# Cross-attention phase start-up: filler matmuls in the first trip, reordered parameter loads on the scalar queue, and the value-bias split moved into the pool loop

A Trainium2 kernel in raw Bass, reviewed for correctness before it was run.

## The reference

~~~python
import numpy as np
import jax
import jax.numpy as jnp
def _softmax(x, axis=-1):
    return jax.nn.softmax(x, axis=axis)
def _gelu(x):
    return jax.nn.gelu(x, approximate=True)
def _silu(x):
    return jax.nn.silu(x)
def _sigmoid(x):
    return jax.nn.sigmoid(x)
def _layernorm(x, axis=-1, eps=1e-05):
    m = jnp.mean(x, axis=axis, keepdims=True)
    v = jnp.var(x, axis=axis, keepdims=True)
    return (x - m) / jnp.sqrt(v + eps)
def _scatter_add(tgt, idx, src, axis=0):
    return tgt.at[idx].add(src)
def _segment_sum(src, seg, n):
    return jax.ops.segment_sum(src, seg, n)
kernel_name = 'mk_decoder_postln_d1_seqx_r4_360cb6'
def setup_inputs(seed: int=0):
    np.random.seed(seed)
    _w = jnp.asarray
    def _rec_inputs():
        import jax
        import jax.numpy as jnp
        _rk = jax.random.key(seed)
        x = -0.0002928 + 1 * jax.random.normal(jax.random.fold_in(_rk, 1), (16, 256, 512), jnp.float32)
        _lenS = 256 - jax.random.randint(jax.random.fold_in(_rk, 7), (16,), 0, max(1, 256 // 4) + 1, jnp.int32)
        _lenS2 = 256 - jax.random.randint(jax.random.fold_in(_rk, 8), (16,), 0, max(1, 256 // 4) + 1, jnp.int32)
        _ctx_2048P = jax.random.normal(jax.random.fold_in(_rk, 11), (16, 16, 512), jnp.float32)
        _ctx_2048c = jax.random.dirichlet(jax.random.fold_in(_rk, 511), 0.3 * jnp.ones((16,), jnp.float32), (16, 256))
        _ctx_2048t = jnp.einsum('bsk,bkd->bsd', _ctx_2048c, _ctx_2048P)
        _ctx_2048t = _ctx_2048t * jax.lax.rsqrt(jnp.mean(jnp.square(_ctx_2048t)) + 1e-12) * 0.953939
        ctx_2048 = -1.39393e-06 + 0.999914 * (_ctx_2048t + 0.3 * jax.random.normal(jax.random.fold_in(_rk, 611), (16, 256, 512), jnp.float32))
        _validS = jnp.arange(256)[None, :] < _lenS[:, None]
        _validS2 = jnp.arange(256)[None, :] < _lenS2[:, None]
        _causal = jnp.tril(jnp.ones((256, 256), dtype=bool))
        mask_Bx1x2048_fk1 = jnp.where(jnp.ones((16, 1, 512), dtype=bool), 1.0, 0.0).astype(jnp.float32)
        return (x, ctx_2048, mask_Bx1x2048_fk1)
    x, ctx_2048, mask_Bx1x2048_fk1 = _rec_inputs()
    def _L0_attn_setup():
        import jax, jax.numpy as jnp
        import numpy as np
        B, L, H, DI, N, R, K = (1, 256, 512, 1024, 16, 128, 4)
        def _silu(v):
            return v * jax.nn.sigmoid(v)
        key = jax.random.key(seed)
        ks = jax.random.split(key, 12)
        s = 0.02
        x = jax.random.normal(ks[0], (B, L, H), jnp.float32)
        W_in_states = jax.random.normal(ks[1], (DI, H), jnp.float32) * s
        W_in_gates = jax.random.normal(ks[2], (DI, H), jnp.float32) * s
        conv_w = jax.random.normal(ks[3], (DI, K), jnp.float32) * 0.2
        conv_b = jax.random.normal(ks[4], (DI,), jnp.float32) * 0.02
        W_dt = jax.random.normal(ks[5], (R, DI), jnp.float32) * s
        W_b = jax.random.normal(ks[6], (N, DI), jnp.float32) * s
        W_c = jax.random.normal(ks[7], (N, DI), jnp.float32) * s
        W_dtproj = jax.random.normal(ks[8], (DI, R), jnp.float32) * 0.1
        b_dtproj = jax.random.uniform(ks[9], (DI,), jnp.float32, minval=-5.0, maxval=-3.0)
        A_log = jnp.log(jnp.broadcast_to(jnp.arange(1, N + 1, dtype=jnp.float32), (DI, N)))
        D = jnp.ones((DI,), jnp.float32)
        W_out = jax.random.normal(ks[10], (H, DI), jnp.float32) * s
        return {'x': x, 'W_in_states': W_in_states, 'W_in_gates': W_in_gates, 'conv_w': conv_w, 'conv_b': conv_b, 'W_dt': W_dt, 'W_b': W_b, 'W_c': W_c, 'W_dtproj': W_dtproj, 'b_dtproj': b_dtproj, 'A_log': A_log, 'D': D, 'W_out': W_out}
    _L0_attn_all = _L0_attn_setup()
    _L0_attn_in = {k: v for k, v in _L0_attn_all.items() if k in ('W_in_states', 'W_in_gates', 'conv_w', 'conv_b', 'W_dt', 'W_b', 'W_c', 'W_dtproj', 'b_dtproj', 'A_log', 'D', 'W_out')}
    del _L0_attn_all
    def _L0_xattn_setup():
        import math
        import jax, jax.numpy as jnp
        import numpy as np
        SIZE = 256
        HEADS = 16
        HEAD_DIM = SIZE // HEADS
        B, T, S = (2, 512, 512)
        NEG = 1000000.0
        key = jax.random.key(seed)
        ks = jax.random.split(key, 10)
        target = jax.random.normal(ks[0], (B, SIZE, T), dtype=jnp.float32)
        source = jax.random.normal(ks[1], (B, SIZE, S), dtype=jnp.float32)
        target_mask = (jax.random.uniform(ks[2], (B, 1, T)) > 0.1).astype(jnp.float32)
        source_mask = (jax.random.uniform(ks[3], (B, 1, S)) > 0.1).astype(jnp.float32)
        scale = 1.0 / math.sqrt(SIZE)
        Wq = jax.random.normal(ks[4], (SIZE, SIZE), dtype=jnp.float32) * scale
        Wk = jax.random.normal(ks[5], (SIZE, SIZE), dtype=jnp.float32) * scale
        Wv = jax.random.normal(ks[6], (SIZE, SIZE), dtype=jnp.float32) * scale
        bq = jax.random.normal(ks[7], (SIZE,), dtype=jnp.float32) * 0.01
        bk = jax.random.normal(ks[8], (SIZE,), dtype=jnp.float32) * 0.01
        bv = jax.random.normal(ks[9], (SIZE,), dtype=jnp.float32) * 0.01
        return {'target': target, 'source': source, 'target_mask': target_mask, 'source_mask': source_mask, 'Wq': Wq, 'bq': bq, 'Wk': Wk, 'bk': bk, 'Wv': Wv, 'bv': bv}
    _L0_xattn_all = _L0_xattn_setup()
    _L0_xattn_in = {k: v for k, v in _L0_xattn_all.items() if k in ('Wq', 'bq', 'Wk', 'bk', 'Wv', 'bv')}
    del _L0_xattn_all
    def _L0_ffn_setup():
        import jax, jax.numpy as jnp
        import numpy as np
        EPS = 1e-05
        def _quant_weight(w):
            scale = jnp.clip(jnp.mean(jnp.abs(w)), EPS, None)
            wq = jnp.clip(jnp.round(w / scale), -1.0, 1.0) * scale
            return w + jax.lax.stop_gradient(wq - w)
        def _quant_act(x):
            scale = 127.0 / jnp.clip(jnp.max(jnp.abs(x), axis=-1, keepdims=True), EPS, None)
            xq = jnp.clip(jnp.round(x * scale), -128.0, 127.0) / scale
            return x + jax.lax.stop_gradient(xq - x)
        def bitlinear(x, w):
            return jnp.einsum('btc,oc->bto', _quant_act(x), _quant_weight(w))
        key = jax.random.key(seed)
        k1, k2, k3 = jax.random.split(key, 3)
        B, T, C, F = (2, 1024, 512, 2048)
        x = jax.random.normal(k1, (B, T, C), dtype=jnp.float32)
        w_gate_up = jax.random.normal(k2, (2 * F, C), dtype=jnp.float32) * 0.02
        w_down = jax.random.normal(k3, (C, F), dtype=jnp.float32) * 0.02
        return {'x': x, 'w_gate_up': w_gate_up, 'w_down': w_down}
    _L0_ffn_all = _L0_ffn_setup()
    _L0_ffn_in = {k: v for k, v in _L0_ffn_all.items() if k in ('w_gate_up', 'w_down')}
    del _L0_ffn_all
    return {'x': x, 'ctx_2048': ctx_2048, 'mask_Bx1x2048_fk1': mask_Bx1x2048_fk1, 'L0_attn_W_in_states': _L0_attn_in['W_in_states'], 'L0_attn_W_in_gates': _L0_attn_in['W_in_gates'], 'L0_attn_conv_w': _L0_attn_in['conv_w'], 'L0_attn_conv_b': _L0_attn_in['conv_b'], 'L0_attn_W_dt': _L0_attn_in['W_dt'], 'L0_attn_W_b': _L0_attn_in['W_b'], 'L0_attn_W_c': _L0_attn_in['W_c'], 'L0_attn_W_dtproj': _L0_attn_in['W_dtproj'], 'L0_attn_b_dtproj': _L0_attn_in['b_dtproj'], 'L0_attn_A_log': _L0_attn_in['A_log'], 'L0_attn_D': _L0_attn_in['D'], 'L0_attn_W_out': _L0_attn_in['W_out'], 'L0_xattn_Wq': _L0_xattn_in['Wq'], 'L0_xattn_bq': _L0_xattn_in['bq'], 'L0_xattn_Wk': _L0_xattn_in['Wk'], 'L0_xattn_bk': _L0_xattn_in['bk'], 'L0_xattn_Wv': _L0_xattn_in['Wv'], 'L0_xattn_bv': _L0_xattn_in['bv'], 'L0_ffn_w_gate_up': _L0_ffn_in['w_gate_up'], 'L0_ffn_w_down': _L0_ffn_in['w_down']}
def reference(x, ctx_2048, mask_Bx1x2048_fk1, L0_attn_W_in_states, L0_attn_W_in_gates, L0_attn_conv_w, L0_attn_conv_b, L0_attn_W_dt, L0_attn_W_b, L0_attn_W_c, L0_attn_W_dtproj, L0_attn_b_dtproj, L0_attn_A_log, L0_attn_D, L0_attn_W_out, L0_xattn_Wq, L0_xattn_bq, L0_xattn_Wk, L0_xattn_bk, L0_xattn_Wv, L0_xattn_bv, L0_ffn_w_gate_up, L0_ffn_w_down):
    import jax
    import jax.numpy as jnp
    def _L0_attn_ref(x, W_in_states, W_in_gates, conv_w, conv_b, W_dt, W_b, W_c, W_dtproj, b_dtproj, A_log, D, W_out):
        import jax, jax.numpy as jnp
        import numpy as np
        B, L, H, DI, N, R, K = (1, 256, 512, 1024, 16, 128, 4)
        def _silu(v):
            return v * jax.nn.sigmoid(v)
        b, l, _ = x.shape
        hs = jnp.einsum('blh,dh->bdl', x, W_in_states)
        gate = jnp.einsum('blh,dh->bdl', x, W_in_gates)
        k = conv_w.shape[-1]
        xpad = jnp.pad(hs, ((0, 0), (0, 0), (k - 1, 0)))
        conv = sum((conv_w[None, :, j, None] * xpad[:, :, j:j + l] for j in range(k)))
        conv = conv + conv_b[None, :, None]
        hs = _silu(conv)
        hst = hs.transpose(0, 2, 1)
        time_step = jnp.einsum('bld,rd->blr', hst, W_dt)
        dt = jax.nn.softplus(time_step @ W_dtproj.T + b_dtproj)
        Bm = jnp.einsum('bld,nd->bln', hst, W_b)
        Cm = jnp.einsum('bld,nd->bln', hst, W_c)
        A = -jnp.exp(A_log)
        dt_bdl = dt.transpose(0, 2, 1)
        dA = jnp.exp(A[None, :, None, :] * dt_bdl[:, :, :, None])
        dBu = dt_bdl[:, :, :, None] * Bm[:, None, :, :] * hs[:, :, :, None]
        dA_l = dA.transpose(2, 0, 1, 3)
        dBu_l = dBu.transpose(2, 0, 1, 3)
        def step(s, inp):
            a, bu = inp
            s = a * s + bu
            return (s, s)
        init = jnp.zeros((b, hs.shape[1], A_log.shape[1]), hs.dtype)
        _, h = jax.lax.scan(step, init, (dA_l, dBu_l))
        y = jnp.einsum('lbdn,bln->bdl', h, Cm)
        y = y + hs * D[None, :, None]
        y = y * _silu(gate)
        out = jnp.einsum('bdl,od->blo', y, W_out)
        return out
    def _L0_xattn_ref(target, source, target_mask, source_mask, Wq, bq, Wk, bk, Wv, bv):
        import math
        import jax, jax.numpy as jnp
        import numpy as np
        SIZE = 256
        HEADS = 16
        HEAD_DIM = SIZE // HEADS
        B, T, S = (2, 512, 512)
        NEG = 1000000.0
        b, _, t = target.shape
        s = source.shape[-1]
        q = jnp.einsum('oc,bct->bot', Wq, target) + bq[None, :, None]
        k = jnp.einsum('oc,bcs->bos', Wk, source) + bk[None, :, None]
        v = jnp.einsum('oc,bcs->bos', Wv, source) + bv[None, :, None]
        q = q.reshape(b, HEADS, HEAD_DIM, t)
        k = k.reshape(b, HEADS, HEAD_DIM, s)
        v = v.reshape(b, HEADS, HEAD_DIM, s)
        dot = jnp.einsum('bhdt,bhds->bhts', q, k) / math.sqrt(HEAD_DIM)
        mask = target_mask[:, :, :, None] * source_mask[:, :, None, :]
        dot = mask * dot - (1.0 - mask) * NEG
        amap = jax.nn.softmax(dot, axis=-1) * mask
        out = jnp.einsum('bhts,bhds->bhdt', amap, v)
        return out.reshape(b, HEADS * HEAD_DIM, t)
    def _L0_ffn_ref(x, w_gate_up, w_down):
        import jax, jax.numpy as jnp
        import numpy as np
        EPS = 1e-05
        def _quant_weight(w):
            scale = jnp.clip(jnp.mean(jnp.abs(w)), EPS, None)
            wq = jnp.clip(jnp.round(w / scale), -1.0, 1.0) * scale
            return w + jax.lax.stop_gradient(wq - w)
        def _quant_act(x):
            scale = 127.0 / jnp.clip(jnp.max(jnp.abs(x), axis=-1, keepdims=True), EPS, None)
            xq = jnp.clip(jnp.round(x * scale), -128.0, 127.0) / scale
            return x + jax.lax.stop_gradient(xq - x)
        def bitlinear(x, w):
            return jnp.einsum('btc,oc->bto', _quant_act(x), _quant_weight(w))
        h = bitlinear(x, w_gate_up)
        a, b = jnp.split(h, 2, axis=-1)
        h = jax.nn.silu(a) * b
        return bitlinear(h, w_down)
    x = _layernorm(x + _L0_attn_ref(x, L0_attn_W_in_states, L0_attn_W_in_gates, L0_attn_conv_w, L0_attn_conv_b, L0_attn_W_dt, L0_attn_W_b, L0_attn_W_c, L0_attn_W_dtproj, L0_attn_b_dtproj, L0_attn_A_log, L0_attn_D, L0_attn_W_out), axis=-1)
    x = _layernorm(x + _L0_xattn_ref(x, ctx_2048, mask_Bx1x2048_fk1, mask_Bx1x2048_fk1, L0_xattn_Wq, L0_xattn_bq, L0_xattn_Wk, L0_xattn_bk, L0_xattn_Wv, L0_xattn_bv), axis=-1)
    x = _layernorm(x + _L0_ffn_ref(x, L0_ffn_w_gate_up, L0_ffn_w_down), axis=-1)
    return x
_drawn_inputs = setup_inputs
def setup_inputs(seed=0):
    import zlib
    import numpy as np
    out = dict(_drawn_inputs(seed))
    spreads = {'L0_attn_D': (1.0, 0.6)}
    factors = {'L0_attn_W_in_states': 3.875,
     'L0_attn_W_in_gates': 3.717,
     'L0_attn_conv_w': 3.768,
     'L0_attn_conv_b': 8.0,
     'L0_attn_W_dt': 8.0,
     'L0_attn_W_b': 8.0,
     'L0_attn_W_c': 8.0,
     'L0_attn_W_dtproj': 8.0,
     'L0_attn_b_dtproj': 8.0,
     'L0_attn_A_log': 8.0,
     'L0_attn_W_out': 3.657,
     'L0_xattn_bv': 8.0}
    for name, (base, spread) in spreads.items():
        noise = np.random.default_rng([zlib.crc32(name.encode()), seed]).standard_normal(out[name].shape)
        drawn = base * np.exp(spread * noise) if base else spread * noise
        out[name] = jnp.asarray(drawn.astype(out[name].dtype))
    for name, factor in factors.items():
        out[name] = (out[name] * factor).astype(out[name].dtype)
    return out
~~~

## The kernel before

This version passed the check below.

Parts that the change does not touch are left out, as marked.

~~~python
from contextlib import ExitStack
import concourse.bass as bass
from concourse import mybir
F32 = mybir.dt.float32
BF16 = mybir.dt.bfloat16
F32R = mybir.dt.float32r
ALU = mybir.AluOpType
ACT = mybir.ActivationFunctionType
AX = mybir.AxisListType
P = 128
BATCH, SEQ, HID = 16, 256, 512
HK = HID // P
SEQT = SEQ // P
INNER, STATES, RANK, TAPS = 1024, 16, 128, 4
DT = INNER // P
NS = 4
CPT = STATES // NS
CHUNK = NS * SEQ
STEPS = DT * CPT
GRP = 2
GROUPS = DT // GRP
RATE_MIN, STOP = 1e-19, 1e22
FF = 2048
GU_COLS = HK * 2 * FF // BATCH
DN_COLS = FF // P * HID // BATCH
PIECE = GU_COLS + DN_COLS
PART = 512
W_PARTS = PIECE // PART
EPS = 1e-5
C_TAP, C_CONVB, C_BDT, C_D, C_ALOG = 0, TAPS, TAPS + 1, TAPS + 2, TAPS + 3
CHAN = TAPS + 3 + STATES
PRODUCTS = {"s": HK, "c": TAPS, "g": HK, "l": 2 * DT, "d": GRP, "t": GRP * SEQT, "o": DT}
COST = {"s": 1, "c": 1, "g": 2, "l": 1, "d": 1, "t": 0.25, "o": 2}
PER = {"s": DT, "c": DT, "g": 4, "l": 1, "d": GROUPS, "t": GROUPS, "o": SEQT}
LONG = [("s", 0, 1), ("s", 1, 1), ("c", 0, 1), ("s", 2, 1), ("g", 0, 1), ("c", 1, 1), ("s", 3, 1), ("c", 2, 1),
        ("c", 3, 1), ("s", 4, 1), ("s", 5, 1), ("c", 4, 1), ("s", 6, 1), ("c", 5, 1), ("s", 7, 1), ("c", 6, 1),
        ("c", 7, 1), ("g", 1, 1), ("l", 0, 1), ("g", 2, 1), ("o", 0, -1), ("g", 3, 1), ("o", 1, -1)]
SHORT = [(0, "d", 1, 0), (3, "t", 3, -1), (6, "d", 2, 0), (11, "t", 0, 0), (12, "d", 3, 0), (18, "t", 1, 0),
         (23, "d", 0, 1), (26, "t", 2, 0)]
LATE_GATES = (2, 3)
LAST_OUT = {4: ((-1, 0, 0, 4),), 5: ((-1, 0, 4, 8),), 8: ((-1, 1, 0, 4),), 9: ((-1, 1, 4, 8),),
            14: ((0, 1, 0, 2),), 18: ((0, 0, 0, 2),), 20: ((0, 0, 2, 4), (0, 1, 2, 4)), 30: ((0, 0, 4, 6), (0, 1, 4, 6))}
LAST_ADD = {7: 0, 11: 1}
ROWS_AT = {("k", 0): (9, 10), ("k", 1): (11, 12), ("q", 0): (13, 14), ("q", 1): (15, 16)}
NORM_AT, NORM_POW, NORM_END = 6, 12, 10
CAST_AT = {"k": 15, "q": 19}
REST_AT = {"k": 18, "q": 21}
AHEAD = [i for _, k, i, off in SHORT if k == "d" and off == 1]
FRONT = [("s", t, 1) for t in range(DT)] + [("l", 0, 1)] + [("d", j, 1) for j in AHEAD] + [("g", i, 1) for i in range(4)]
LAG = {"s": 2, "c": 2, "g": 2, "l": 3, "d": 2, "t": 2, "o": 1}
SKIP_COST = 0.5
IN_PARTS = 4
BUS = 4
BANKS = 4
PROJ = 7 - BANKS
HALVES = 2
HALF = CHUNK // HALVES
def bank_of_half(k, half):
    return (HALVES * k + half) % BANKS
BACK = BANKS // HALVES
assert STEPS % BACK == 0
POOL_STEPS = (0, 4, 6, 10, 14, 16, 20, 22, 25, 28)
DVE_STEPS = [k for k in range(STEPS) if k not in POOL_STEPS]
POOL_AT, SUM_AT = 3, 2
BU_OF = [(k % BUS,) for k in range(STEPS)]
# ... lines 66 to 91 left out
UNITS, PARTS = plan()
ENDS = {u: k for k, row in enumerate(PARTS) for u, lo, hi in row if hi == PRODUCTS[UNITS[u][0]]}
def ended(kind, index):
    return next(ENDS[u] for u, (k, i, _) in enumerate(UNITS) if (k, i) == (kind, index))
SILU_U = ended("c", DT - 1) + LAG["c"]
SILU_G = ended("g", 3) + LAG["g"]
SP_AT = [ended("d", j) + LAG["d"] for j in range(GROUPS)]
SOFT = 2
W_AT = (11, 19, 23)
FINISH_LATE = True
# ... lines 102 to 104 left out
def state_space_phase(nc, xT, x, w_in, w_bc, w_dt, w_dtproj, w_out, chan, ident, w_ffn, bc_scratch, w_scales, x1,
                      ctxt, mask, wq, wk, chan_qk, stack_d, mask_d, x1n_d):
    with ExitStack() as ctx:
        def sb(name, shape, dt=F32):
            return ctx.enter_context(nc.sbuf_tensor(name, shape, dt))
        def sem(name):
            return ctx.enter_context(nc.semaphore(name))
# ... lines 112 to 142 left out
        own_w = win_sb.ap().rearrange("p k s c -> p (k s c)")
        def in_w(first, count):
            return own_w[:, first:first + count]
        a_wk, a_wq = [in_w(i * HID, HID).rearrange("p (k o) -> p k o", k=SEQT) for i in range(2)]
# ... lines 147 to 158 left out
        def ps(name, shape):
            return ctx.enter_context(nc.psum_tensor(name, shape, F32))
# ... lines 161 to 270 left out
        def _(sp):
            def at(a, first):
                return a.rearrange("b s h -> (b s h)")[bass.ds(first * SEQ * HID, SEQ * HID)]
            def load_xT(f):
# ... lines 275 to 293 left out
            for dst, src in ((chan_sb, chan), (id_sb, ident)):
                sp.dma_start(dst.ap(), src).then_inc(params, 16)
            sp.dma_start(mk, mask).then_inc(mk_in, 16)
            for part in range(IN_PARTS):
# ... lines 298 to 368 left out
        def _(pe):
            pe.wait_ge(params, 2 * 16)
            def unit(bank, kind, i, f, par, lo, hi):
                n, proj = PRODUCTS[kind], proj_banks[:, bank]
# ... lines 373 to 446 left out
            def front():
# ... lines 448 to 462 left out
                pe.wait_ge(wout_in, 16)
            def last_units(b, par, k, first):
                for pos, lo, hi in PARTS[k]:
                    kind, i, off = UNITS[pos]
                    if kind != "o" and active(b + off):
                        if first[0] is None:
                            first[0] = unit_before(pos, b)
                        pe.wait_ge(ev[first[0][0]], first[0][1])
                        unit(0, kind, i, b + off, par if off == 0 else 1 - par, lo, hi)
                        first[0] = kind, seq(kind, b + off, i)
# ... lines 473 to 533 left out
        def _(act):
            act.preload_act_table_set("silu_and_others")
            act.wait_ge(params, 2 * 16)
            act.wait_ge(set_up, 1)
            def rates():
# ... lines 539 to 579 left out
            def decays(b, k):
# ... lines 581 to 584 left out
                for half in range(HALVES):
# ... lines 586 to 590 left out
                    for i in range(NS // HALVES):
                        n, bank, first = half * NS // HALVES + i, bank_of_half(k, half), i * SEQ
                        a = act.activation(states[:, bank, first:first + SEQ], dt[:, t, :], ACT.Exp,
                                           scale=negA[:, t, c * NS + n:c * NS + n + 1])
                    a.then_inc(decay_ready, 1)
# ... lines 596 to 668 left out
        def _(pool):
            pool.memset(w_sum[:, :], 0.0)
            pool.memset(mk_rows[:, MASK_AT[1] + len(PAIRS):, :], -1.0)
            pool.wait_ge(mk_in, 16)
            pool.tensor_scalar(mk_n, mk, 1.0, NEG, ALU.subtract, ALU.mult)
            for side, part in enumerate((mk, mk_n)):
                at = [MASK_AT[side] + [pair[side] for pair in PAIRS].index(i) for i in range(2)]
# ... lines 676 to 679 left out
                pool.drain()
                pool.tensor_tensor(mk_rows[:, at[1], :].bitcast(F32R), part, mk_rows[:, at[0], :], ALU.subtract)
            pool.drain()
            pool.engine_nop().then_inc(mk_ready, 1)
            def inputs(b, k):
                t, c = k // CPT, k % CPT
# ... lines 686 to 702 left out
            def last_rows(k):
# ... lines 704 to 708 left out
                for kind, at in REST_AT.items():
                    if at == k:
                        x, parts = a_kf if kind == "k" else a_qf, a_parts[kind]
                        pool.wait_ge(a_cast[kind], 1)
                        pool.tensor_tensor(parts[:, 1].bitcast(F32R), x, parts[:, 0], ALU.subtract).then_inc(a_rest[kind], 1)
            def body(b, par):
                for k in range(STEPS):
# ... lines 716 to 729 left out
        def _(dve):
# ... lines 731 to 733 left out
            dve.drain()
            dve.engine_nop().then_inc(set_up, 1)
            dve.wait_ge(params, 2 * 16)
            for t in range(DT):
                for j in range(TAPS):
                    dve.tensor_scalar(diagW[:, t, j, :], id_sb[:, :], chan_sb[:, t, j:j + 1], None, ALU.mult)
                dve.tensor_scalar(diagD[:, t, :], id_sb[:, :], chan_sb[:, t, C_D:C_D + 1], None, ALU.mult)
            dve.drain()
            dve.engine_nop().then_inc(set_up, 1)
            def convolve(t):
                x, dst = xpad[:, t % 2, :], u[:, 0, t, :]
# ... lines 745 to 752 left out
            def front():
                for t in range(DT):
                    convolve(t)
                dve.engine_nop().then_inc(mm["c"], PER["c"])
                for j in AHEAD:
                    weigh_inputs(dve, 0, 0, j)
# ... lines 759 to 831 left out
HEADS, HDIM = 16, 16
KEYS = HID
TT = HID // P
HG = 4
HGROUPS = HEADS // HG
NEG = 1.0e6
MAGIC = 1.5 * 2.0 ** 23
PAIRS = ((0, 0), (0, 1), (1, 0))
BLK = len(PAIRS) * HDIM
ROWS1 = BLK + len(PAIRS)
ROWS2 = ROWS1 + 2
MASK_AT = (0, len(PAIRS))
MASK_ROWS = MASK_AT[1] + ROWS2 - BLK
SIDES = 2
SIDE = P // SIDES
GS = HG // SIDES
LOADS = 2 * 2 * SIDES
STORES = 2 * len(PAIRS)
VW = 32
OSB = HGROUPS + 1
S_BANKS = 3
MISC = ((0, "m", 2, 0), (1, "k", 0, 2), (2, "k", 1, 2), (3, "q", 0, 2), (4, "q", 1, 2),
        (5, "turn", 0, -1), (6, "turn", 1, -1), (7, "turn", 2, -1), (8, "turn", 3, -1), (9, "m", 0, 1),
        (10, "back", 0, -1), (11, "v", 0, 1), (12, "v", 1, 1), (13, "back", 1, -1), (14, "m", 1, 1))
MAXIMA = ((0, 1), (2,), (3,))
SPLIT_AT = {"k": 4, "q": 8}
PER_BATCH = {"k": 2, "q": 2, "m": len(MAXIMA), "turn": TT, "back": 2, "v": 2}
def cross_attention_phase(nc, x1, ctxt, mask, maskT, wq, wk, wv, chan_qk, bv, ident, w_ffn, w_scales, stack_d, mask_d, m_d, x1n_d, w_tern, x2):
    with ExitStack() as ctx:
        def sb(name, shape, dt=F32):
            return ctx.enter_context(nc.sbuf_tensor(name, shape, dt))
        def sem(name):
            return ctx.enter_context(nc.semaphore(name))
        def ps(name, shape):
            return ctx.enter_context(nc.psum_tensor(name, shape, F32))
        wq_sb = sb("wq_sb", [P, SEQT, SEQ])
        wk_sb = sb("wk_sb", [P, SEQT, SEQ])
        wv_sb = sb("wv_sb", [P, SEQT, SEQ])
        qkb = sb("qkb", [P, 2, SEQT])
        id2 = sb("id2", [P, P])
        x1r = sb("x1r", [P, SEQT, HID])
        x1n = sb("x1n", [P, SEQT, HID])
        ctx_sb = sb("ctx_sb", [P, 2, SEQT, HID])
        m_bc = sb("m_bc", [P, HID])
        m_bc4 = sb("m_bc4", [P, HID])
        vm = sb("vm", [P, TT])
        nm = sb("nm", [P, TT])
        qf = sb("qf", [P, SEQT, HID])
        kf = sb("kf", [P, SEQT, HID])
        parts = sb("parts", [P, 2, SEQT, HID])
        qst = sb("qst", [P, 2, HEADS // SIDES, HID])
        kst = sb("kst", [P, 2, HEADS // SIDES, HID])
        bvs = sb("bvs", [P, SEQ])
        pick = sb("pick", [P, P])
        back_sb = sb("back_sb", [P, HID])
        vaug = sb("vaug", [P, 2, TT, HEADS, VW])
        pt = sb("pt", [P, 2, HG, TT, HID])
# ... lines 889 to 902 left out
        rs = sb("rs", [P, SEQT])
        s1_ps = ps("s1_ps", [P, S_BANKS, HID])
        s2_ps = ps("s2_ps", [P, S_BANKS, HID])
        pv_ps = ps("pv_ps", [P, HID])
        misc = ps("misc", [P, HID])
        params = sem("params2")
        x1r_in = sem("x1r_in")
        ctx_in = sem("ctx_in")
# ... lines 911 to 916 left out
        parts_out = sem("parts_out")
        stack_in = [sem(f"stack_in{g}") for g in range(HGROUPS)]
        m_out = sem("m_out")
        m_in = [sem(f"m_in{g}") for g in range(HGROUPS)]
# ... lines 921 to 934 left out
        v_masked = sem("v_masked")
        bvs_ready = sem("bvs_ready")
        m4_ready = sem("m4_ready")
        x2_added = sem("x2_added")
# ... lines 939 to 954 left out
        def has(kind, batch):
            return made_here(batch) if kind in "kq" else active(batch)
        def score(batch, u, tt):
            return (batch * HEADS + u) * TT + tt
        def other(u):
            return u ^ 1
        def freed(kind, value):
# ... lines 962 to 974 left out
        def _(sp):
            def wait(s, value):
                if not isinstance(value, int):
                    sp.wait_ge(params, 16)
                sp.wait_ge(s, value)
            def rows(a, b, size):
# ... lines 981 to 991 left out
            def load_group(f, par, g, operands=(0, 1)):
                m, h0 = g // 2, g % 2 * HG
                for opnd in operands:
                    st = (qst, kst)[opnd]
                    at = f * MASK_ROWS + MASK_AT[opnd]
                    count = (MASK_AT[1], MASK_ROWS)[opnd] - MASK_AT[opnd]
                    src = mask_d[at * HID:(at + count) * HID].rearrange("(r o t) -> r o t", t=HID, o=1)
                    for side in range(SIDES):
                        first, h1 = side * SIDE, h0 + side * GS
                        sp.dma_start(st[first:first + BLK, par, g * GS:(g + 1) * GS, :],
                                     stack_d[opnd, m, :, h1:h1 + GS, :]).then_inc(stack_in[g], 16)
                        sp.dma_start(st[first + BLK:first + BLK + count, par, g * GS:(g + 1) * GS, :],
                                     src.to_broadcast([count, GS, HID])).then_inc(stack_in[g], 16)
            def max_rows(b, par, idx):
                groups = MAXIMA[idx]
                lo, hi = groups[0], groups[-1] + 1
                if not (isinstance(b, int) and b == 0):
                    for g in groups:
                        wait(m_in[g], b * (SIDES * 16))
                wait(m_split, seq("m", b, idx))
                sp.dma_start(m_d[lo:hi].rearrange("g a c t -> c g a t"), m_parts[:, lo:hi]).then_inc(m_out, 16)
                wait(m_out, b * (len(MAXIMA) * 16) + (idx + 1) * 16)
                for g in groups:
                    by_side = m_d[g].rearrange("a (j s i) t -> s a j (i t)", s=SIDES, i=TT)
                    for side in range(SIDES):
                        first = side * SIDE
                        sp.dma_start(qst[first + ROWS1:first + ROWS2, par, g * GS:(g + 1) * GS, :], by_side[side]).then_inc(m_in[g], 16)
            load_group(0, 0, 0)
            load_x1(1)
# ... lines 1021 to 1024 left out
            def body(b, par):
# ... lines 1026 to 1046 left out
                if active(f):
                    if active(s):
                        for g in range(HGROUPS):
                            wait(stack_in[g], f * (LOADS * 16))
                    wait(k_split, f)
                    store_parts(1)
# ... lines 1053 to 1082 left out
            sp.wait_ge(w_piece_out, BATCH * 16)
        @block.tensor
        def _(pe):
            def scores_max(s, par, u, tt):
                if tt == 0 and u % HG == 0:
                    pe.wait_ge(stack_in[u // HG], (s + 1) * (LOADS * 16))
                n = score(s, u, tt)
                if n >= S_BANKS:
                    pe.wait_ge(s1_free, n - S_BANKS + 1)
                first, slot = u % SIDES * SIDE, u // SIDES
                pe.matmul(s1_ps[:, n % S_BANKS, :], qst[first:first + ROWS1, par, slot, tt * P:(tt + 1) * P].bitcast(F32R),
                          kst[first:first + ROWS1, par, slot, :].bitcast(F32R), start=True, stop=True).then_inc(s1_ready, 1)
            def scores_exp(b, par, u, st):
                if st == 0 and u % HG == 0:
                    pe.wait_ge(m_in[u // HG], (b + 1) * (SIDES * 16))
                n = score(b, u, st)
                if n >= S_BANKS:
                    pe.wait_ge(exp_done, n - S_BANKS + 1)
                first, slot = other(u) % SIDES * SIDE, u // SIDES
                pe.matmul(s2_ps[:, n % S_BANKS, :], kst[first:first + ROWS2, par, slot, st * P:(st + 1) * P].bitcast(F32R),
                          qst[first:first + ROWS2, par, slot, :].bitcast(F32R), start=True, stop=True).then_inc(s2_ready, 1)
            def values(b, par, g, st):
                if st == 0:
                    if g == 0:
                        pe.wait_ge(v_masked, (b + 1) * PER_BATCH["v"])
                    pe.wait_ge(exp_done, b * 64 + 16 * (g + 1))
                    if not (isinstance(b, int) and b == 0 and g == 0):
                        pe.wait_ge(o_copied, b * HGROUPS + g)
                for j in range(HG):
                    m = pe.matmul(pv_ps[j * VW:(j + 1) * VW, :], vaug[:, par, st, g * HG + j, :],
                                  pt[:, g % 2, j, st, :], start=(st == 0), stop=(st == TT - 1))
                if st == TT - 1:
                    m.then_inc(pv_done, 1)
            def shared(pos, b, par):
                _, kind, idx, off = MISC[pos]
                batch = b + off
                before = misc_before(pos, b)
                if before is not None:
                    pe.wait_ge(*freed(*before))
                else:
                    pe.wait_ge(kq_params, 3 * 16)
                if isinstance(b, int) and b == -1 and kind in "mv":
                    pe.wait_ge(params, 4 * 16)
                    pe.wait_ge(vaug_set, 1)
                if kind in "kq":
# ... lines 1128 to 1139 left out
                elif kind == "v":
                    if isinstance(batch, int) and batch == 0:
                        pe.wait_ge(ctx_in, 16)
                        pe.wait_ge(bvs_ready, 1)
                    for a in range(2):
                        st = 2 * idx + a
                        for k in range(SEQT):
                            m = pe.matmul(misc[:, a * SEQ:(a + 1) * SEQ], ctx_sb[:, 1 - par, k, st * P:(st + 1) * P],
                                          wv_sb[:, k, :], start=(k == 0), stop=False)
                        m = pe.matmul(misc[:, a * SEQ:(a + 1) * SEQ], pick[:, :].bitcast(F32R), bvs[:, :].bitcast(F32R),
                                      start=False, stop=True)
                elif kind == "turn":
                    pe.wait_ge(o_copied, (batch + 1) * HGROUPS)
                    for g in range(HGROUPS):
                        m = pe.transpose(misc[:, g * P:(g + 1) * P], o_sb[:, (batch * HGROUPS + g) % OSB, idx * P:(idx + 1) * P], id2[:, :])
                elif kind == "back":
                    pe.wait_ge(ev["turn"], (batch + 1) * TT)
                    for tt in range(TT):
                        m = pe.transpose(misc[:, tt * P:(tt + 1) * P],
                                         on_sb[:, tt, idx * 8:(idx + 1) * 8, :].rearrange("p h d -> p (h d)"), id2[:, :])
                else:
                    pe.wait_ge(s1_free, score(batch, (MAXIMA[idx][-1] + 1) * HG, 0))
                    for i, g in enumerate(MAXIMA[idx]):
                        m = pe.transpose(misc[0:HG * TT, i * P:(i + 1) * P], mmax[:, g, :], id2[:, :])
                m.then_inc(mm[kind], 1)
            def body(b, par):
                s, n = b + 1, b - 1
                for u in range(HEADS):
                    g = u // HG - 1
                    for tt in range(TT):
                        if active(s):
                            scores_max(s, 1 - par, u, tt)
                        if active(b):
                            scores_exp(b, par, u, tt)
                        if tt == 1 and g >= 0 and active(b):
                            values(b, par, g, u % HG)
                        if tt == 1 and g < 0 and active(n):
                            values(n, 1 - par, HGROUPS - 1, u % HG)
                    for pos, (unit, kind, _, off) in enumerate(MISC):
                        if unit == u and has(kind, b + off):
                            shared(pos, b, par)
            run(pe, body)
        @block.scalar
        def _(act):
            act.preload_act_table_set("exp_and_others")
            def exponentials(b, u, half):
                g = u // HG
                if u % HG == 0 and half == 0 and not (isinstance(b, int) and b == 0 and g < 2):
                    act.wait_ge(pv_done, b * HGROUPS + g - 1)
                for st in (2 * half, 2 * half + 1):
                    act.wait_ge(s2_ready, b * 64 + u * TT + st + 1)
                    act.activation(pt[:, g % 2, other(u) % HG, st, :], s2_ps[:, score(b, u, st) % S_BANKS], ACT.Exp).then_inc(exp_done, 1)
            def load_ctx(f, par):
                src = ctxt[bass.ds(f * (SEQ * HID), SEQ * HID)].rearrange("(i p h) -> p i h", p=P, h=HID)
                act.dma_start(ctx_sb[:, par], src).then_inc(ctx1_in if isinstance(f, int) and f == 1 else ctx_in, 16)
            act.wait_ge(stack_in[0], LOADS * 16)
            load_ctx(1, 1)
            for dst, src in ((wk_sb, wk), (wq_sb, wq), (qkb, chan_qk)):
                act.dma_start(dst.ap(), src).then_inc(kq_params, 16)
            load_ctx(0, 0)
            for dst, src in ((id2, ident), (wv_sb, wv), (w_sc, w_scales)):
                act.dma_start(dst.ap(), src).then_inc(params, 16)
            act.dma_start(back_sb[:, 0:SEQ], bv.partition_broadcast(P)).then_inc(params, 16)
            def round_part(kind, f):
                x = kf if kind == "k" else qf
                act.wait_ge(ev[kind], seq(kind, f, 1))
                if kind == "q":
                    act.wait_ge(parts_out, (f - 1) * (STORES * 16) + STORES // 2 * 16)
                elif not (isinstance(f, int) and f == 1):
                    act.wait_ge(parts_out, (f - 1) * (STORES * 16))
                act.activation(parts[:, 0].bitcast(F32R), x[:, :, :], ACT.Copy).then_inc(cast[kind], 1)
            def mask_values(s, par, idx):
                if idx == 0:
                    act.wait_ge(vm_in, (s + 1) * 16)
                act.wait_ge(mm["v"], seq("v", s, idx))
                if s == 0 and idx == 0:
                    act.wait_ge(vaug_set, 1)
                for a in range(2):
                    st = 2 * idx + a
                    m = act.activation(vaug[:, par, st, :, 0:HDIM], misc[:, a * SEQ:(a + 1) * SEQ].rearrange("p (h d) -> p h d", h=HEADS),
                                       ACT.Identity, scale=vm[:, st:st + 1])
                m.then_inc(v_masked, 1)
            def copy_back(n, idx):
                act.wait_ge(mm["back"], seq("back", n, idx))
                if not (n == 0 and idx == 0):
                    act.wait_ge(x2_added, n * 2 + idx)
                act.activation(back_sb[:, :], misc[:, :], ACT.Copy).then_inc(ev["back"], 1)
            def copy_values(b, g):
                act.wait_ge(pv_done, b * HGROUPS + g + 1)
# ... lines 1229 to 1231 left out
            def body(b, par):
                f, n = b + 2, b - 1
                for u in range(HEADS):
                    if active(b):
                        exponentials(b, u, 0)
                    for unit, kind, idx, off in MISC:
                        if unit == u - 1 and kind == "m" and active(b + off):
# ... lines 1239 to 1242 left out
                            for g in MAXIMA[idx]:
                                if not (isinstance(b, int) and b + off == 0):
                                    act.wait_ge(m_in[g], (b + off) * (SIDES * 16))
                            turned = misc[0:HG * TT, 0:count * P].rearrange("c (g t) -> c g t", g=count)
                            act.activation(m_parts[:, g0:g0 + count, 0, :].bitcast(F32R), turned, ACT.Copy)
# ... lines 1248 to 1253 left out
                    for kind, unit in SPLIT_AT.items():
                        if u == unit and active(f):
                            round_part(kind, f)
                    if u % HG == HG - 1:
                        g, batch = (u // HG - 1, b) if u >= HG else (HGROUPS - 1, n)
                        if active(batch):
                            copy_values(batch, g)
                    if active(b):
                        exponentials(b, u, 1)
                    if u == 14 and active(f + 1):
                        if active(b + 1):
                            act.wait_ge(v_masked, (b + 1) * 2 + 2)
                        load_ctx(f + 1, 1 - par)
            run(act, body)
        @block.gpsimd
        def _(pool):
            pool.memset(half_neg[:, :], -0.5)
            pool.memset(pick[:, :], 0.0)
            pool.drain()
            pool.memset(pick[0:1, :], 1.0)
            pool.memset(pick[32:33, :], 1.0)
            pool.wait_ge(params, 4 * 16)
            pool.drain()
            pool.tensor_copy(bvs[:, :].bitcast(F32R), back_sb[:, 0:SEQ])
            pool.drain()
            pool.tensor_tensor(bvs[32:64, :].bitcast(F32R), back_sb[32:64, 0:SEQ], bvs[32:64, :], ALU.subtract)
            pool.drain()
            pool.engine_nop().then_inc(bvs_ready, 1)
            def normalise(f):
                if not (isinstance(f, int) and f == 1):
                    pool.wait_ge(x1n_out, (f - 1) * 16)
                for i in range(SEQT):
                    m = pool.tensor_scalar(x1n[:, i, :], x1r[:, i, :], mv[:, i, 0:1], rs[:, i:i + 1], ALU.subtract, ALU.mult)
                m.then_inc(ln_done, 1)
            def quarter_mask(f):
                pool.wait_ge(mbc_in, f * 16)
                if f > 1:
                    pool.wait_ge(ev["q"], seq("q", f - 1, 1))
                pool.tensor_scalar(m_bc4[:, :], m_bc[:, :], HDIM ** -0.5, 1.0, ALU.mult, ALU.mult).then_inc(m4_ready, 1)
            def add_back(n, idx):
                if idx == 0:
                    pool.wait_ge(xres_in, (n + 1) * 16)
                pool.wait_ge(ev["back"], seq("back", n, idx))
                pool.tensor_tensor(xres[:, idx, :], xres[:, idx, :], back_sb[:, :], ALU.add).then_inc(x2_added, 1)
            def subtract_part(kind, batch):
                x, done = (kf, k_split) if kind == "k" else (qf, q_split)
                pool.wait_ge(cast[kind], batch)
                pool.tensor_tensor(parts[:, 1].bitcast(F32R), x[:, :, :], parts[:, 0], ALU.subtract).then_inc(done, 1)
            def split_maxima(batch, idx):
                pool.wait_ge(ev["m"], seq("m", batch, idx))
                n, g0 = len(MAXIMA[idx]), MAXIMA[idx][0]
                r, groups = m_r[:, 0:n, :], slice(g0, g0 + n)
                pool.tensor_tensor(m_parts[:, groups, 1, :].bitcast(F32R), r, m_parts[:, groups, 0, :], ALU.subtract).then_inc(m_split, 1)
            def quantise(batch, u):
                if u == 6:
# ... lines 1309 to 1319 left out
                    pool.tensor_scalar(w_raw[:, :], w_raw[:, :], 1.0, MAGIC, ALU.mult, ALU.add)
                elif u == 12:
                    pool.tensor_scalar(w_int[:, :], w_raw[:, :], MAGIC, 1.0, ALU.subtract, ALU.mult).then_inc(w_piece_done, 1)
            def body(b, par):
                f = b + 2
                for u in range(HEADS):
                    if u == 0 and active(f):
                        pool.wait_ge(ve_ready, f)
                        pool.tensor_tensor(rs[:, :], ve[:, :], half_neg[:, :], ALU.pow)
                        pool.drain()
                        normalise(f)
                        quarter_mask(f)
                    for unit, kind, idx, off in MISC:
                        if unit == u - 1 and active(b + off):
                            if kind == "m":
                                split_maxima(b + off, idx)
                            if kind == "back":
                                add_back(b + off, idx)
                    for kind, unit in SPLIT_AT.items():
                        if u == unit and active(f):
                            subtract_part(kind, f)
                    if active(b):
                        quantise(b, u)
                    pool.drain()
            run(pool, body)
        @block.vector
        def _(dve):
            dve.memset(vaug.ap(), 0.0)
            dve.drain()
            dve.memset(vaug[:, :, :, :, HDIM:HDIM + 1], 1.0).then_inc(vaug_set, 1)
            def row_max(s, u, tt):
                n, c = score(s, u, tt), u % HG * TT + tt
                dve.wait_ge(s1_ready, n + 1)
                dve.tensor_reduce(mmax[:, u // HG, c:c + 1], s1_ps[:, n % S_BANKS], AX.X, ALU.max).then_inc(s1_free, 1)
            def norm_stats(f):
                dve.wait_ge(x1r_in, f * 16)
                for i in range(SEQT):
                    dve.bn_stats(stats[:, i, :], x1r[:, i, :])
                dve.drain()
                for i in range(SEQT):
                    dve.bn_aggr(mv[:, i, :], stats[:, i, :])
                dve.drain()
                dve.tensor_scalar(ve[:, :], mv[:, :, 1], EPS, None, ALU.add).then_inc(ve_ready, 1)
# ... lines 1363 to 1383 left out
            def body(b, par):
                f, s = b + 2, b + 1
                for u in range(HEADS):
                    if active(s):
                        row_max(s, u, 0)
                    for unit, kind, idx, off in MISC:
                        if unit == u - 1 and kind in ("k", "q", "turn") and has(kind, b + off):
                            evacuate(kind, b + off, idx, 1 - par if off % 2 else par)
                    for tt in range(1, TT):
                        if active(s):
                            row_max(s, u, tt)
                    if u == 0 and active(f):
                        norm_stats(f)
                    dve.drain()
            run(dve, body)
FK = FF // P
CH = 512
CHUNKS = FF // CH
TILES = BATCH * SEQ // P
QMAX = 127.0
def feed_forward_phase(nc, x2, w_tern, w_scales, ident_bf, out):
    with ExitStack() as ctx:
        def sb(name, shape, dt=F32):
            return ctx.enter_context(nc.sbuf_tensor(name, shape, dt))
        def sem(name):
            return ctx.enter_context(nc.semaphore(name))
        def ps(name, shape, dt=F32):
            return ctx.enter_context(nc.psum_tensor(name, shape, dt))
# ... lines 1412 to 1474 left out
        UNROLL = 4
# ... lines 1476 to 1479 left out
        def _(sp):
# ... lines 1481 to 1498 left out
            load_gu(1)
            def body(t, slot, stores):
                if active(t + 3):
                    wait(a_loaded_use, t + 3)
# ... lines 1503 to 1508 left out
                if active(t - 2):
                    wait(y_ready, t - 1)
                    sp.dma_start(rows(out, t - 2), yo[:, slot % 2, :]).then_inc(y_out[slot % 2], 16)
            run(sp, body)
            for stored in y_out:
                sp.wait_ge(stored, TILES // 2 * 16)
        @block.tensor
        def _(pe):
            pe.wait_ge(idb_in, 16)
            def second_product(t):
# ... lines 1519 to 1525 left out
                mm.then_inc(dn_mm, 1)
            def body(t, slot, stores):
                for c in range(CHUNKS):
                    if active(t):
# ... lines 1530 to 1535 left out
                        for side in range(2):
                            for k in range(HK):
                                mm = pe.matmul(gu_ps[:, c % 2, side, :], xqT[:, slot % 2, k, :],
                                               gu[:, c, side, k, :],
                                               start=(k == 0), stop=(k == HK - 1))
# ... lines 1541 to 1559 left out
        def _(act):
            act.preload_act_table_set("silu_and_others")
            act.wait_ge(magic_set, 1)
            def body(t, slot, stores):
                par = slot % 2
                h = hh[:, 1 - par, :]
                for c in range(CHUNKS):
# ... lines 1567 to 1595 left out
        def _(pool):
            pool.memset(half_neg[:, :], -0.5)
            pool.drain()
            def body(t, slot, stores):
                if active(t + 2):
                    pool.wait_ge(a_var, t + 3)
# ... lines 1602 to 1607 left out
        def _(dve):
# ... lines 1609 to 1612 left out
            dve.drain()
            def body(t, slot, stores):
                par = slot % 2
                y = yo[:, par, :]
                def gate_up(c):
# ... lines 1618 to 1624 left out
                def largest(c):
                    if active(t):
                        dve.wait_ge(h_done, t * CHUNKS + c + 1)
                        dve.tensor_reduce(hmax[:, par, c:c + 1], hh[:, par, c * CH:(c + 1) * CH], AX.X, ALU.max,
                                          apply_absolute_value=True)
                if active(t + 1) or active(t - 1):
                    if active(t - 1):
# ... lines 1632 to 1641 left out
                if active(t + 1):
                    dve.wait_ge(scales, t + 2)
                    if not (isinstance(t, int) and t == -1):
                        dve.wait_ge(xq_ready, t + 1)
                    dve.tensor_scalar(xq[:, :], x2n[:, (slot + 1) % 4, :], factor[:, 0:1], MAGIC,
                                      ALU.mult, ALU.add).then_inc(xq_shift, 1)
                gate_up(0)
# ... lines 1649 to 1658 left out
                if active(t - 2):
                    dve.wait_ge(dn_mm, t - 1)
                    if not (isinstance(t, int) and t < 4):
                        dve.wait_ge(y_out[par], stores * 16)
                    dve.scalar_tensor_tensor(y, dn_ps[:, :], deq[:, par, 1:2], x2n[:, (slot + 2) % 4, :],
                                             ALU.mult, ALU.add).then_inc(dn_read, 1)
                largest(1)
# ... lines 1666 to 1669 left out
                if active(t + 2):
                    dve.wait_ge(a_rstd, t + 3)
                    dve.tensor_scalar(x2n[:, (slot + 2) % 4, :], x2r[:, :], a_mv[:, 0:1], a_rs[:, :],
                                      ALU.subtract, ALU.mult).then_inc(a_loaded_use, 1)
                largest(2)
                if active(t - 2):
# ... lines 1676 to 1683 left out
                if active(t - 2):
                    dve.wait_ge(c_rstd, t - 1)
                    dve.tensor_scalar(y, y, c_mv[:, 0:1], c_rs[:, :], ALU.subtract, ALU.mult).then_inc(y_ready, 1)
                largest(3)
                dve.drain()
            run(dve, body)
def build(nc, ins, out):
    def dram(name, shape, dt=F32):
        return nc.dram_tensor(name, shape, dt, kind="Internal").ap()
# ... lines 1693 to 1707 left out
def kernel(**inputs):
# ... lines 1709 to 1740 left out
    for name, a in arrays.items():
        arrays[name] = a = np.ascontiguousarray(a)
        ins[name] = nc.dram_tensor("in_" + name, a.shape, mb.dt.from_np(a.dtype), kind="ExternalInput").ap()
    out = nc.dram_tensor("out", (BATCH, SEQ, HID), mb.dt.float32, kind="ExternalOutput").ap()
# ... lines 1745 to 1748 left out
~~~

## The change

In the first trip of the cross-attention loop the only scores computed are those for the row maxima of batch 0, so the tensor engine idles and its clock can fall back. The change fills that trip with extra score matmuls into the unused `s2_ps` banks to keep the array warm. It also issues the context and K/Q weights of batch 1 at once, and holds the less urgent loads until the second stack group has arrived. The pool engine splits the value bias at unit 9 of the first trip, so the first layer norm no longer waits behind those loads.

~~~diff
--- before.py
+++ after.py
@@ -853,8 +853,9 @@
 MISC = ((0, "m", 2, 0), (1, "k", 0, 2), (2, "k", 1, 2), (3, "q", 0, 2), (4, "q", 1, 2),
         (5, "turn", 0, -1), (6, "turn", 1, -1), (7, "turn", 2, -1), (8, "turn", 3, -1), (9, "m", 0, 1),
         (10, "back", 0, -1), (11, "v", 0, 1), (12, "v", 1, 1), (13, "back", 1, -1), (14, "m", 1, 1))
 MAXIMA = ((0, 1), (2,), (3,))
+BIAS_AT, FILL = 9, 3
 SPLIT_AT = {"k": 4, "q": 8}
 PER_BATCH = {"k": 2, "q": 2, "m": len(MAXIMA), "turn": TT, "back": 2, "v": 2}
 def cross_attention_phase(nc, x1, ctxt, mask, maskT, wq, wk, wv, chan_qk, bv, ident, w_ffn, w_scales, stack_d, mask_d, m_d, x1n_d, w_tern, x2):
     with ExitStack() as ctx:
@@ -1100,8 +1101,14 @@
                     pe.wait_ge(exp_done, n - S_BANKS + 1)
                 first, slot = other(u) % SIDES * SIDE, u // SIDES
                 pe.matmul(s2_ps[:, n % S_BANKS, :], kst[first:first + ROWS2, par, slot, st * P:(st + 1) * P].bitcast(F32R),
                           qst[first:first + ROWS2, par, slot, :].bitcast(F32R), start=True, stop=True).then_inc(s2_ready, 1)
+            def busy_work(par, u, tt):
+                for i in range(FILL):
+                    h = other(u) if i % 2 == 0 else u
+                    first, slot = h % SIDES * SIDE, h // SIDES
+                    pe.matmul(s2_ps[:, i % S_BANKS, :], qst[first:first + ROWS1, par, slot, tt * P:(tt + 1) * P].bitcast(F32R),
+                              kst[first:first + ROWS1, par, slot, :].bitcast(F32R), start=True, stop=True)
             def values(b, par, g, st):
                 if st == 0:
                     if g == 0:
                         pe.wait_ge(v_masked, (b + 1) * PER_BATCH["v"])
@@ -1168,8 +1175,10 @@
                     g = u // HG - 1
                     for tt in range(TT):
                         if active(s):
                             scores_max(s, 1 - par, u, tt)
+                        if not active(b) and active(s):
+                            busy_work(1 - par, u, tt)
                         if active(b):
                             scores_exp(b, par, u, tt)
                         if tt == 1 and g >= 0 and active(b):
                             values(b, par, g, u % HG)
@@ -1191,12 +1200,12 @@
                     act.activation(pt[:, g % 2, other(u) % HG, st, :], s2_ps[:, score(b, u, st) % S_BANKS], ACT.Exp).then_inc(exp_done, 1)
             def load_ctx(f, par):
                 src = ctxt[bass.ds(f * (SEQ * HID), SEQ * HID)].rearrange("(i p h) -> p i h", p=P, h=HID)
                 act.dma_start(ctx_sb[:, par], src).then_inc(ctx1_in if isinstance(f, int) and f == 1 else ctx_in, 16)
-            act.wait_ge(stack_in[0], LOADS * 16)
             load_ctx(1, 1)
             for dst, src in ((wk_sb, wk), (wq_sb, wq), (qkb, chan_qk)):
                 act.dma_start(dst.ap(), src).then_inc(kq_params, 16)
+            act.wait_ge(stack_in[1], LOADS * 16)
             load_ctx(0, 0)
             for dst, src in ((id2, ident), (wv_sb, wv), (w_sc, w_scales)):
                 act.dma_start(dst.ap(), src).then_inc(params, 16)
             act.dma_start(back_sb[:, 0:SEQ], bv.partition_broadcast(P)).then_inc(params, 16)
@@ -1271,15 +1280,17 @@
             pool.memset(pick[:, :], 0.0)
             pool.drain()
             pool.memset(pick[0:1, :], 1.0)
             pool.memset(pick[32:33, :], 1.0)
-            pool.wait_ge(params, 4 * 16)
             pool.drain()
-            pool.tensor_copy(bvs[:, :].bitcast(F32R), back_sb[:, 0:SEQ])
-            pool.drain()
-            pool.tensor_tensor(bvs[32:64, :].bitcast(F32R), back_sb[32:64, 0:SEQ], bvs[32:64, :], ALU.subtract)
-            pool.drain()
-            pool.engine_nop().then_inc(bvs_ready, 1)
+            def split_bias():
+                pool.wait_ge(params, 4 * 16)
+                pool.drain()
+                pool.tensor_copy(bvs[:, :].bitcast(F32R), back_sb[:, 0:SEQ])
+                pool.drain()
+                pool.tensor_tensor(bvs[32:64, :].bitcast(F32R), back_sb[32:64, 0:SEQ], bvs[32:64, :], ALU.subtract)
+                pool.drain()
+                pool.engine_nop().then_inc(bvs_ready, 1)
             def normalise(f):
                 if not (isinstance(f, int) and f == 1):
                     pool.wait_ge(x1n_out, (f - 1) * 16)
                 for i in range(SEQT):
@@ -1337,8 +1348,10 @@
                                 add_back(b + off, idx)
                     for kind, unit in SPLIT_AT.items():
                         if u == unit and active(f):
                             subtract_part(kind, f)
+                    if b == -1 and u == BIAS_AT:
+                        split_bias()
                     if active(b):
                         quantise(b, u)
                     pool.drain()
             run(pool, body)
~~~

## The check

The check is the build for the chip, then a run in the instruction-level simulator with its race detector on. The run must end, and the outputs must be finite and agree with the reference within bounds. The ways it can end:

A. it passes
B. a data race: two accesses to the same memory (SBUF, PSUM or DRAM) that nothing orders, a PSUM bank conflict among them
C. a semaphore race: a wait that different increments can meet, or an increment or clear that is not ordered with a wait and can change what the wait sees
D. deadlock or hang: instructions wait on each other for ever, whether the build finds the cycle, the simulator stops, or the run times out
E. NaN or inf turns up in an output or on the way
F. wrong values: finite, but they differ from the reference by more than the check allows
G. a read of memory that was never written or still holds another tile's data, or an access out of bounds
H. the build refuses the kernel: no space, an operand or instruction that the hardware rules do not allow, or a check of the builder such as low-precision accumulation
I. the chip stops the program with an error

## The review, before the run

**Filler matmuls, writes.** `busy_work` runs only under `not active(b) and active(s)`, which is b = -1 with s = 0. At b = 16, s = 17 is inactive. That gives 16 × 4 × 3 = 192 matmuls into banks 0 to 2 of `s2_ps`.
- The only reader shown is `exponentials`, which starts at b = 0 and waits `s2_ready >= n + 1`. Only `scores_exp` increments that semaphore, so the fillers do not shift its count.
- `scores_exp` for n = 0, 1, 2 has no `exp_done` wait, but it follows every filler in tensor program order with `start=True`. Filler data is therefore overwritten before any read.
- `s1_ps`, `s2_ps`, `pv_ps` and `misc` take 3 + 3 + 1 + 1 = 8 banks, so no other tensor shares these banks.

**Same bank, two row halves.** This place deserves the least trust. `first` is 0 or 64, so fillers alternate row tiles, and bank 0 changes side when u advances, with no semaphore between the two writes. The Trainium skill's PSUM page warns that writes from different row tiles into one bank and quadrant can collide.
- The order around u = 0 to 1 is bank 0 (side 1), bank 1 (side 0), bank 2 (side 1), `s1_ps` (side 1), bank 0 (side 0).
- Two later side-1 matmuls stand between the two bank 0 writes, and neighbouring matmuls always use different banks.
- The TensorE page says that matmuls start and complete in order. `values` already relies on this by signalling only its last matmul.

**Filler matmuls, reads.** `other(u)` is `u ^ 1`, so it stays in the group of four whose `stack_in[u // HG]` wait sits in `scores_max` just before.
- Rows 0 to 50 (`ROWS1` = 48 + 3) are filled on both sides by the eight loads of `load_group`, and `LOADS * 16` = 128 covers all eight.
- `max_rows` writes rows 51 and 52 only.
- Batch 2 reuses this buffer. It must not be loaded before batch 0's `scores_exp` has used it, and those matmuls come after the fillers.

**Scalar queue.** `load_ctx(1, 1)` and the three `kq_params` loads lose their wait. They read the context and projection weights into buffers that nothing in this phase writes before them. The sync queue, DVE and pool also write SBUF immediately at phase entry, so the phase boundary already has to be safe.
- Counts are unchanged: `kq_params` 48, `params` 64, `ctx1_in` 16, and `ctx_in` 16 before the next load.
- The new `stack_in[1]` wait needs group 1 of batch 0. The tensor engine needs that at u = 4, and sync waits for every group before `wait(k_split, f)`.
- It could hang only if sync issued group 1 behind scalar work that comes after this wait, the held loads or the loop. The hidden preamble lines after `load_x1(1)` are the natural place for those loads.

**Bias split.** The new chain is tensor u = 11 (`bvs_ready`), then pool u = 9, then pool u = 8 (`cast["q"]`), then scalar u = 8 (`parts_out` 48), then sync storing the K parts after pool u = 4.
- Tensor u = 11 already depended on scalar u = 10 through the `misc` hand-over of "m". Scalar u = 8 was therefore already upstream, and no cycle closes.
- `params` is issued before the scalar loop.
- `back_sb` is first overwritten by `copy_back(0, 0)` at b = 1. That follows `mm["back"]`, which follows the tensor engine's wait on `bvs_ready`.
- `half_neg` and `pick` still have drains after their memsets.
- `w_sc` is first used by `quantise` at b = 0, after the pool has waited for 64 in trip -1.
- K and Q use `wk_sb`, `wq_sb` and `qkb`, all under `kq_params`. The pool's earlier `params` wait therefore ordered nothing they need.

**Trip test.** `if b == -1` has no `isinstance` guard. If b were symbolic and the comparison truthy, the split would repeat on overwritten `back_sb`. Indices such as `n % S_BANKS`, the plain slice `mask_d[at * HID:...]` and the existing `s == 0` and `n == 0` tests point to integer trips here.

**Numerics.** No filler result is read, and the bias arithmetic is the same.

Chances: A 84%, B 6%, C 2%, D 4%, E 0.5%, F 1.5%, G 1%, H 0.5%, I 0.5%.

Forecast: A

## The result

The version failed with a data race.

~~~text
PsumBankConflict: PSUM bank conflict (core 0): PE WRITE(s2_ps) and the earlier PE WRITE(s2_ps) both use PSUM bank 3, partitions 0-31, and nothing orders them: the earlier instruction is PE instruction #6529 and engine PE is only synchronized with PE instructions through #6520. PSUM collision: two Tensor Engine matmuls from different row tiles (stationary operands at SBUF partitions 64 and 0, tiling mode 64x128) write the same PSUM bank quadrant (partitions 0-127 and 0-127) without ordering. The PE array runs different row tiles of one tiling mode concurrently; on trn2 this is NRT error 1004 (PSUM_COLLISION) at 4 or more fp32 columns per matmul and silently wrong sums at 1-2 columns. Order the two with a semaphore wait, or put them on different banks. (neuron-cc's scheduler fences such pairs, in a pass concourse does not run; Tile serializes the accesses to each PSUM bank.)
Prior Instruction I-22579 :  PE Matmult out=[dt.float32@s2_ps_set:[[1536, 128], [1, 512]]] in=[dt.float32r@kst_set+524288:[[8192, 51], [1, 512]], dt.float32r@qst_set+524672:[[8192, 51], [1, 128]]] start_tensor_calc=True stop_tensor_calc=True tile_size=(64, 128) tile_position=(64, 0) 
Current Instruction I-22584 :  PE Matmult out=[dt.float32@s2_ps_set:[[1536, 128], [1, 512]]] in=[dt.float32r@kst_set:[[8192, 51], [1, 512]], dt.float32r@qst_set:[[8192, 51], [1, 128]]] start_tensor_calc=True stop_tensor_calc=True tile_size=(64, 128) tile_position=(0, 0) 
~~~

## The repair

A later version passed the same check. Against the failing version:

~~~diff
--- before.py
+++ after.py
@@ -1100,19 +1100,19 @@
                 if n >= S_BANKS:
                     pe.wait_ge(exp_done, n - S_BANKS + 1)
                 first, slot = other(u) % SIDES * SIDE, u // SIDES
                 pe.matmul(s2_ps[:, n % S_BANKS, :], kst[first:first + ROWS2, par, slot, st * P:(st + 1) * P].bitcast(F32R),
                           qst[first:first + ROWS2, par, slot, :].bitcast(F32R), start=True, stop=True).then_inc(s2_ready, 1)
             def busy_work(par, u, tt):
                 for i in range(FILL):
                     h = other(u) if i % 2 == 0 else u
                     first, slot = h % SIDES * SIDE, h // SIDES
-                    pe.matmul(s2_ps[:, i % S_BANKS, :], qst[first:first + ROWS1, par, slot, tt * P:(tt + 1) * P].bitcast(F32R),
+                    pe.matmul(s2_ps[:, h % SIDES, :], qst[first:first + ROWS1, par, slot, tt * P:(tt + 1) * P].bitcast(F32R),
                               kst[first:first + ROWS1, par, slot, :].bitcast(F32R), start=True, stop=True)
             def values(b, par, g, st):
                 if st == 0:
                     if g == 0:
                         pe.wait_ge(v_masked, (b + 1) * PER_BATCH["v"])
                     pe.wait_ge(exp_done, b * 64 + 16 * (g + 1))
                     if not (isinstance(b, int) and b == 0 and g == 0):
                         pe.wait_ge(o_copied, b * HGROUPS + g)
                 for j in range(HG):
@@ -1170,19 +1170,19 @@
                         m = pe.transpose(misc[0:HG * TT, i * P:(i + 1) * P], mmax[:, g, :], id2[:, :])
                 m.then_inc(mm[kind], 1)
             def body(b, par):
                 s, n = b + 1, b - 1
                 for u in range(HEADS):
                     g = u // HG - 1
                     for tt in range(TT):
                         if active(s):
                             scores_max(s, 1 - par, u, tt)
-                        if not active(b) and active(s):
+                        if not active(b) and active(s) and u < HEADS - 1:
                             busy_work(1 - par, u, tt)
                         if active(b):
                             scores_exp(b, par, u, tt)
                         if tt == 1 and g >= 0 and active(b):
                             values(b, par, g, u % HG)
                         if tt == 1 and g < 0 and active(n):
                             values(n, 1 - par, HGROUPS - 1, u % HG)
                     for pos, (unit, kind, _, off) in enumerate(MISC):
                         if unit == u and has(kind, b + off):
~~~

## Which parts matter

Each of these was run through the same check:

- only the part of the repair at lines 1109 to 1109 (from `pe.matmul(s2_ps[:, i % S_BANKS, :], qst[first:first + ROWS1, par, slot`) of the failing version: failed with a data race, as before
- only the part of the repair at lines 1179 to 1179 (from `if not active(b) and active(s):`) of the failing version: failed with a data race, as before

## Why

**The fault.** `busy_work` picks the bank by `s2_ps[:, i % S_BANKS, :]` and the row half by `h = other(u) if i % 2 == 0 else u` with `first = h % SIDES * SIDE`. For even `u` the halves start at partitions 64, 0, 64 for banks 0, 1, 2 of `s2_ps`. For odd `u` they start at 0, 64, 0. So every bank changes row tile whenever `u` advances, and the fillers contain no wait.

**The reported pair.** `s1_ps` takes the first three banks, so bank 3 is bank 0 of `s2_ps`, written at i = 0.
- Prior: `kst_set+524288` is 64 rows of 8192, so partition 64, slot 0. `qst_set+524672` is 384 elements further, so tt = 3. Slot 0 with h = 1 gives u = 0, tt = 3, i = 0.
- Current: both offsets are 0, so partition 0, tt = 0, h = 0. That is u = 1, tt = 0, i = 0.

Between them come fillers i = 1 and i = 2 and `scores_max` for u = 1, tt = 0. That score is n = 4, and its wait is `s1_free` >= 2. The row maximum n = 1 has then been taken, so the PE is known to have finished score n = 1 (u = 0, tt = 1) and nothing later.

Counting matmuls from that score to the prior filler gives nine: three fillers, score 2, three fillers, score 3, filler i = 0. The message says `#6520` and `#6529`, a distance of nine, which fits if semaphore waits are not numbered.

In the older code each reuse of an `s1_ps` or `s2_ps` bank waits until its previous contents have been read, so the earlier write is covered. `scores_max` waits on `s1_free` and `scores_exp` on `exp_done`, both with `n - S_BANKS + 1`.

**The repair.** Both lines are needed: each was run alone and failed with a data race.
- `s2_ps[:, h % SIDES, :]` ties bank 0 to partition 0 and bank 1 to partition 64. No filler bank changes row tile any more.
- `u < HEADS - 1` handles the hand-over to trip b = 0. There `scores_exp` n = 0 writes bank 0 from partition 64 (`other(0) % SIDES * SIDE`) and has no `exp_done` wait, since n < 3. Repaired fillers at u = 15 would write bank 0 from partition 0.
- With u = 15 left out, the last fillers belong to u = 14. Trip 0 begins with score n = 64, which waits `s1_free` >= 62. That proves score 61 (u = 15, tt = 1) complete, and it follows every filler in program order.

With the first line alone, the fillers after score 61 stay uncovered. With the second line alone, the pair reported above is untouched. The runs of parts print no message, so where each of them stopped is inferred.

This is a cure and not a silencing: one pair cannot share a bank any more, and the other is ordered by an existing wait. The number of fillers falls from 192 to 180.

The scalar queue's moved wait, the early loads and `split_bias` have nothing to do with it. They are unchanged in the version that passed.

## On a chip

Harm is possible: the Trainium skill's PSUM page reports that two TensorE writes from different row tiles of one tiling mode into one bank and quadrant raise error 1004 at four or more fp32 columns, and these write 512. The filler data is never read, so the error status is the main danger from the reported pair; at the hand-over to trip 0 a real score could be involved. Nothing shown settles whether matmuls this far apart in the queue would really overlap on silicon.

## The review in hindsight

The review found the exact place, listed the right order of banks and sides, called it the least trusted place, and still gave B only 6%.

The wrong step is the conclusion drawn from "Two later side-1 matmuls stand between the two bank 0 writes, and neighbouring matmuls always use different banks", closed by "matmuls start and complete in order". Distance in the queue and in-order completion were taken as ordering of the writes. Matmuls of different row tiles can run at the same time, so starting and ending in order does not keep their writes apart.

The support drawn from `values` does not carry over. Its four matmuls per step go to different column tiles (`pv_ps[j * VW:(j + 1) * VW, :]`), and its `then_inc` on the last matmul concerns a reader, not two writers of different row tiles.

The code showed the rule beforehand: `scores_max` and `scores_exp` both wait with `n - S_BANKS + 1` before they reuse a bank, and `busy_work` does not. The hand-over to `scores_exp` was also passed on program order and `start=True` alone. Its row half was not compared with that of the u = 15 fillers: bank 0 from partition 0, then n = 0 from partition 64.

## What to carry to other kernels

When matmuls contract over fewer than 128 rows, write down the start partition of the operands beside the PSUM bank for each one. Two writes of one bank quadrant from different row tiles of one tiling mode need a wait that covers the earlier one or an explicit drain between them; program order and matmuls in between do not count for the checker. Do this for filler or dummy matmuls too, although nobody reads their result. Check the hand-over to the next real user of the bank as well as the loop itself.
